# Splitting the last shared-expert hidden chunk into two token halves across PE, ACT and DVE

A Trainium2 kernel in raw Bass, reviewed for correctness before it was run.

## The reference

~~~python
import numpy as np
import jax
import jax.numpy as jnp
def _softmax(x, axis=-1):
    return jax.nn.softmax(x, axis=axis)
def _gelu(x):
    return jax.nn.gelu(x, approximate=True)
def _silu(x):
    return jax.nn.silu(x)
def _sigmoid(x):
    return jax.nn.sigmoid(x)
def _layernorm(x, axis=-1, eps=1e-05):
    m = jnp.mean(x, axis=axis, keepdims=True)
    v = jnp.var(x, axis=axis, keepdims=True)
    return (x - m) / jnp.sqrt(v + eps)
def _scatter_add(tgt, idx, src, axis=0):
    return tgt.at[idx].add(src)
def _segment_sum(src, seg, n):
    return jax.ops.segment_sum(src, seg, n)
kernel_name = 'mk_seq_preln_d1_jaxref_r8_56d71a'
def setup_inputs(seed: int=0):
    np.random.seed(seed)
    _w = jnp.asarray
    def _L0_attn_setup():
        import math
        import jax, jax.numpy as jnp
        import numpy as np
        B, T, H = (2, 256, 128)
        NH, WINDOW = (16, 32)
        HD = H // NH
        key = jax.random.key(seed)
        ks = jax.random.split(key, 4)
        x = jax.random.normal(ks[0], (B, T, H), dtype=jnp.float32)
        W_qkv = jax.random.normal(ks[1], (H, 3 * H), dtype=jnp.float32) * (1.0 / math.sqrt(H))
        b_qkv = jnp.zeros((3 * H,), dtype=jnp.float32)
        W_out = jax.random.normal(ks[2], (H, H), dtype=jnp.float32) * (1.0 / math.sqrt(H))
        b_out = jnp.zeros((H,), dtype=jnp.float32)
        return {'x': x, 'W_qkv': W_qkv, 'b_qkv': b_qkv, 'W_out': W_out, 'b_out': b_out}
    _L0_attn_in = _L0_attn_setup()
    def _L0_ffn_setup():
        import jax, jax.numpy as jnp
        import numpy as np
        DIM = 128
        HID = 512
        E = 8
        TOPK = 2
        ALPHA = 2.0
        B, T = (1, 256)
        DOWN_SCALE = 0.01
        key = jax.random.key(seed)
        ks = jax.random.split(key, 8)
        s = 1.0 / np.sqrt(DIM)
        sh = 1.0 / np.sqrt(HID)
        return {'x': jax.random.normal(ks[0], (B, T, DIM), jnp.float32), 'w_router': jax.random.uniform(ks[1], (DIM, E), jnp.float32, -s, s), 'w_up': jax.random.uniform(ks[2], (E - 1, DIM, HID), jnp.float32, -s, s), 'w_gate': jax.random.uniform(ks[3], (E - 1, DIM, HID), jnp.float32, -s, s), 'w_down': jax.random.normal(ks[4], (E - 1, HID, DIM), jnp.float32) * DOWN_SCALE, 'ws_up': jax.random.uniform(ks[5], (DIM, HID), jnp.float32, -s, s), 'ws_gate': jax.random.uniform(ks[6], (DIM, HID), jnp.float32, -s, s), 'ws_down': jax.random.normal(ks[7], (HID, DIM), jnp.float32) * DOWN_SCALE}
    _L0_ffn_in = _L0_ffn_setup()
    _d = {'L0_attn_x': _L0_attn_in['x'], 'L0_attn_W_qkv': _L0_attn_in['W_qkv'], 'L0_attn_b_qkv': _L0_attn_in['b_qkv'], 'L0_attn_W_out': _L0_attn_in['W_out'], 'L0_attn_b_out': _L0_attn_in['b_out'], 'L0_ffn_w_router': _L0_ffn_in['w_router'], 'L0_ffn_w_up': _L0_ffn_in['w_up'], 'L0_ffn_w_gate': _L0_ffn_in['w_gate'], 'L0_ffn_w_down': _L0_ffn_in['w_down'], 'L0_ffn_ws_up': _L0_ffn_in['ws_up'], 'L0_ffn_ws_gate': _L0_ffn_in['ws_gate'], 'L0_ffn_ws_down': _L0_ffn_in['ws_down']}
    _x0 = _d['L0_attn_x']
    _d['L0_attn_x'] = jax.random.normal(jax.random.fold_in(jax.random.key(seed), 1), (8, 512, 128), dtype=_x0.dtype)
    del _x0
    return _d
def reference(L0_attn_x, L0_attn_W_qkv, L0_attn_b_qkv, L0_attn_W_out, L0_attn_b_out, L0_ffn_w_router, L0_ffn_w_up, L0_ffn_w_gate, L0_ffn_w_down, L0_ffn_ws_up, L0_ffn_ws_gate, L0_ffn_ws_down):
    def _L0_attn_ref(x, W_qkv, b_qkv, W_out, b_out):
        import math
        import jax, jax.numpy as jnp
        import numpy as np
        B, T, H = (2, 256, 128)
        NH, WINDOW = (16, 32)
        HD = H // NH
        b, t, h = x.shape
        qkv = x @ W_qkv + b_qkv
        qkv = qkv.reshape(b, t, 3, NH, HD)
        qkv = jnp.transpose(qkv, (2, 0, 3, 1, 4))
        q, k, v = (qkv[0], qkv[1], qkv[2])
        scores = jnp.einsum('bnid,bnjd->bnij', q, k) / math.sqrt(HD)
        idx = jnp.arange(t)
        diff = idx[:, None] - idx[None, :]
        mask = (diff < 0) | (diff >= WINDOW)
        scores = jnp.where(mask[None, None], -jnp.inf, scores)
        attn = jax.nn.softmax(scores, axis=-1)
        out = jnp.einsum('bnij,bnjd->bnid', attn, v)
        out = jnp.transpose(out, (0, 2, 1, 3)).reshape(b, t, h)
        return out @ W_out + b_out
    def _L0_ffn_ref(x, w_router, w_up, w_gate, w_down, ws_up, ws_gate, ws_down):
        import jax, jax.numpy as jnp
        import numpy as np
        DIM = 128
        HID = 512
        E = 8
        TOPK = 2
        ALPHA = 2.0
        B, T = (1, 256)
        DOWN_SCALE = 0.01
        logits = x @ w_router
        probs = jax.nn.softmax(logits.astype(jnp.float32), axis=-1).astype(logits.dtype)
        topk_vals, topk_idx = jax.lax.top_k(probs, TOPK)
        up = jnp.einsum('btd,edh->ebth', x, w_up)
        gate = jax.nn.silu(jnp.einsum('btd,edh->ebth', x, w_gate))
        exp_out = jnp.einsum('ebth,ehd->ebtd', up * gate, w_down)
        out = jnp.zeros_like(x)
        eids = jnp.arange(E - 1)
        for i in range(TOPK - 1):
            idx_i = topk_idx[..., i]
            sel = (idx_i[None, :, :] == eids[:, None, None]).astype(x.dtype)
            gathered = jnp.einsum('ebt,ebtd->btd', sel, exp_out)
            out = out + ALPHA * topk_vals[..., i:i + 1] * gathered
        shared = x @ ws_up * jax.nn.silu(x @ ws_gate) @ ws_down
        return out + shared
    x = L0_attn_x
    x = x + _L0_attn_ref(_layernorm(x, axis=-1), L0_attn_W_qkv, L0_attn_b_qkv, L0_attn_W_out, L0_attn_b_out)
    x = x + _L0_ffn_ref(_layernorm(x, axis=-1), L0_ffn_w_router, L0_ffn_w_up, L0_ffn_w_gate, L0_ffn_w_down, L0_ffn_ws_up, L0_ffn_ws_gate, L0_ffn_ws_down)
    return x
_drawn_inputs = setup_inputs
def setup_inputs(seed=0):
    import zlib
    import numpy as np
    out = dict(_drawn_inputs(seed))
    spreads = {'L0_attn_b_qkv': (0.0, 0.1), 'L0_attn_b_out': (0.0, 0.1)}
    factors = {'L0_ffn_w_router': 3.015,
     'L0_ffn_w_up': 2.869,
     'L0_ffn_w_gate': 2.977,
     'L0_ffn_w_down': 2.875}
    for name, (base, spread) in spreads.items():
        noise = np.random.default_rng([zlib.crc32(name.encode()), seed]).standard_normal(out[name].shape)
        drawn = base * np.exp(spread * noise) if base else spread * noise
        out[name] = jnp.asarray(drawn.astype(out[name].dtype))
    for name, factor in factors.items():
        out[name] = (out[name] * factor).astype(out[name].dtype)
    return out
~~~

## The kernel before

This version passed the check below.

Parts that the change does not touch are left out, as marked.

~~~python
import itertools
import math
from contextlib import ExitStack
import concourse.bass as bass
from concourse import mybir
def windowed_attention_top1_moe_kernel(
    nc, x, w_qkv, b_qkv, w_out, b_out, w_router, w_up, w_gate, w_down, ws_up, ws_gate, ws_down, out
):
    f32, f32r, bf16 = mybir.dt.float32, mybir.dt.float32r, mybir.dt.bfloat16
    i32, u32 = mybir.dt.int32, mybir.dt.uint32
    ALU = mybir.AluOpType
    ACT = mybir.ActivationFunctionType
    AX = mybir.AxisListType
    B, T, D = x.shape
    P = 128
    NH, HD, WIN = 16, 8, 32
    BLK = 32
    NJ = P // BLK
    KEYS = 2 * BLK
    HPG = BLK // HD
    NG = NH // HPG
    TPB = T // P
    NT = B * TPB
    TPP = 2
    PPB = TPB // TPP
    NP = B * PPB
    HALVES = 2
    GPH = NG // HALVES
    HPB = TPP * HPG
    E = w_router.shape[1]
    NE = E - 1
    HID = w_up.shape[2]
    NC = HID // P
    SHARED = NE
    MT = (NT * P - NE) // P + NE
    TO_TILE = 1.5 * 2.0**23 * P
    GATE, TOKEN = D, D + 1
    ROW = D + 4
    LATE = 2
    WARM = 128
    FILL = 10
    PADS = 4
    RING = 4
    NOBODY = 2 * NT * P
    ALPHA, EPS = 2.0, 1e-5
    MASKED = -1e30
    SCALE = 1.0 / math.sqrt(HD)
    VW = HD + 1
    ctx = ExitStack()
    with ctx:
        place = {}
        def sb(name, shape, dt=f32):
            place[name] = nc.sbuf_base
            return ctx.enter_context(nc.sbuf_tensor(name, shape, dt))
        def sb_over(old, name, shape, dt=f32):
            return nc.alloc_sbuf_tensor_at(name, shape, dt, offset=place[old])
        def sem(name):
            return ctx.enter_context(nc.semaphore(name))
# ... lines 59 to 101 left out
        V = sb("V", [P, 2, TPB, NH, VW])
# ... lines 103 to 105 left out
        PT = sb("PT", [P, HALVES, GPH * HPB * KEYS])
        rden = sb("rden", [P, TPP, NH])
        On = sb("On", [P, TPP, D])
        OT = sb("OT", [P, TPP, D])
# ... lines 110 to 152 left out
        VD = (VD_even, VD_odd)
        K = sb_over("logit_d", "K", [P, T])
        sorted_rows = nc.dram_tensor("sorted_rows", [MT * P, 2 * ROW], f32, kind="Internal").ap()
        sorted_halves = sorted_rows.rearrange("t (a r) -> (t a) r", a=2)
        psS = ctx.enter_context(nc.psum_tensor("psS", [P, 2, 1024], f32))
        psG = psS[:, :, :].rearrange("p a (g c) -> p (a g) c", c=512)
        psO = ctx.enter_context(nc.psum_tensor("psO", [P, 2, 512], f32))
        psA = ctx.enter_context(nc.psum_tensor("psA", [P, 512], f32))
        psB = ctx.enter_context(nc.psum_tensor("psB", [P, 512], f32))
        OPC = 256
# ... lines 163 to 224 left out
        def _(sp):
# ... lines 226 to 229 left out
            sp.dma_start(wr_sb[:, 0:E], w_router).then_inc(wr_in, 16)
            sp.dma_start(up_sb[:, SHARED, :], ws_up).then_inc(shared_in[0], 16)
            sp.dma_start(gate_sb[:, SHARED, :], ws_gate).then_inc(shared_in[1], 16)
            sp.dma_start(
                down_sb[:, SHARED, :].rearrange("p (c d) -> p c d", d=D), ws_down.rearrange("(c p) d -> p c d", p=P)
            ).then_inc(shared_in[2], 16)
            def spread_values(n):
# ... lines 237 to 246 left out
                for j in range(NJ):
                    r = slice(j * BLK, (j + 1) * BLK)
                    sp.dma_start(wide[r, :, 1, j, :, :], from_v[r, :, :, :]).then_inc(done, 16)
                    if j > 0:
                        sp.dma_start(wide[r, :, 0, j, :, :], from_v[(j - 1) * BLK : j * BLK, :, :, :]).then_inc(done, 16)
                sp.dma_start(wide[0:BLK, 1:, 0, 0, :, :], from_v[P - BLK :, 0 : TPB - 1, :, :]).then_inc(done, 16)
            def load_down(e):
                sp.dma_start(
# ... lines 255 to 264 left out
            pad_runs = sorted_rows.rearrange("(p i) r -> p i r", p=P)
            def write_pads(lo, hi):
                sp.dma_start(pad_runs[:, lo:hi, :], pad_rows[:, 0 : hi - lo, :]).then_inc(pads_written, 16)
            spread_values(0)
            for n in range(1, B):
# ... lines 270 to 303 left out
        def _(pool):
# ... lines 305 to 323 left out
            make(pool.memset(block_mask[:, :], 0.0))
            def block_masks(lo, hi):
                for j in range(lo, hi):
                    m = block_mask[j * BLK : (j + 1) * BLK, :]
# ... lines 328 to 359 left out
            after["masks"] = made[0]
            def moments(lo, hi, seen, count):
                pool.wait_ge(seen, count)
                t = slice(lo, hi)
# ... lines 364 to 375 left out
                then(pool.tensor_tensor(ln_ve[:, t], ln_ve[:, t], ln_a[:, t], ALU.add))
            def deviations(lo, hi):
                t = slice(lo, hi)
                then(pool.tensor_tensor(rstd[:, t], ln_ve[:, t], power[:, 0:1].to_broadcast([P, hi - lo]), ALU.pow))
            def shifts(lo, hi, done):
                t = slice(lo, hi)
                pool.tensor_tensor(ln_b[:, t], mean[:, t], rstd[:, t], ALU.mult).then_inc(done, 1)
            def first_norm_of(lo, hi):
                moments(lo * TPB, hi * TPB, stats1_done, hi - 1)
                deviations(lo * TPB, hi * TPB)
# ... lines 386 to 408 left out
            split_done = [0, 0]
            def split_high(e, hi, whole, done):
                w = slice(e * HID, (e + 1) * HID)
                pool.tensor_copy(hi[:, w], whole[:, w]).then_inc(done, 1)
            def split_low(e, hi, whole, lo, done):
                w = slice(e * HID, (e + 1) * HID)
                split_done[0] += 2
                pool.wait_ge(done, split_done[0] - 1)
                pool.tensor_tensor(lo[:, w], whole[:, w], hi[:, w].bitcast(f32), ALU.subtract).then_inc(done, 1)
            def split(n, low):
                e = (SHARED, *range(NE), SHARED, *range(NE))[n]
# ... lines 420 to 448 left out
            def first_parts():
                pool.wait_ge(xn2T_ready, 1)
                pool.wait_ge(pv_done, (B - 1) * TPB + 1)
                pool.tensor_copy(xn2T_hi[:, 0:T], xn2T[:, 0:T]).then_inc(first_hi_ready, 1)
                pool.wait_ge(first_hi_ready, 1)
                pool.wait_ge(xt_done, B)
                pool.tensor_tensor(first_lo[:, :], xn2T[:, 0:T], xn2T_hi[:, 0:T].bitcast(f32), ALU.subtract).then_inc(
                    first_lo_ready, 1
                )
# ... lines 458 to 463 left out
            EARLY, SPLITS = 5 * PPB, PPB
# ... lines 465 to 512 left out
            make_pads()
            def last_deviations(lo, hi):
                t = slice(G2 + lo, G2 + hi)
                pool.wait_ge(aggregated, hi)
# ... lines 517 to 526 left out
            def scatter(g):
# ... lines 528 to 530 left out
                ).then_inc(x_scattered, 16)
            def scatter_half(g, half, done):
                n = g - (B - LATE) * TPB
                pool.indirect_dma_start(
                    out=sorted_halves, out_offset=bass.IndirectOffsetOnAxis(half_pos_u[:, half, n : n + 1], 0),
                    in_=rows[:, g, half, :], in_offset=None,
                ).then_inc(done, 16)
            pool.wait_ge(pads_written, 16 * -(-MT // PADS))
            pool.wait_ge(gates_ready, 1)
# ... lines 540 to 564 left out
        def _(act):
# ... lines 566 to 618 left out
            def evict_v(n, odd):
# ... lines 620 to 624 left out
                ).then_inc(v_ready, 1)
            def exponentials(p, half):
                act.wait_ge(shifted, p * HALVES + half + 1)
                if p > 0:
                    act.wait_ge(pt_done, (p - 1) * HALVES + half + 1)
                nc.scalar.activation(Pr[:, half, :], psS[:, half, :], ACT.Exp, scale=SCALE).then_inc(exp_done, 1)
            def evict_proj(p):
                act.wait_ge(op_done, p + 1)
# ... lines 633 to 650 left out
            def turned_batch(b):
                act.wait_ge(rows_turned, b + 1)
                act.wait_ge(s_done, HALVES * ((B - 1) * PPB if b < 4 else NP))
                bank = psO[:, 1, :] if b == B - 1 else psA[:, :]
                nc.scalar.copy(xn2T[:, b * T : (b + 1) * T], bank).then_inc(xn2T_ready, 1)
            def high_part(b):
                act.wait_ge(xn2T_ready, b + 1)
                act.wait_ge(pv_done, NT)
                nc.scalar.copy(xn2T_hi[:, b * T : (b + 1) * T], xn2T[:, b * T : (b + 1) * T]).then_inc(xn2T_hi_ready, 1)
            def pair(p):
                b, h = divmod(p, PPB)
# ... lines 662 to 695 left out
            evict_logits(0)
            def shared_silu(b, c, first=False):
                act.wait_ge(g_done, b * NC + (c + 1))
                if c >= 2 or not first:
                    act.wait_ge(h_done, b * NC + (c - 1))
                else:
                    act.wait_ge(pv_done, NT)
                nc.scalar.activation(sg[:, c % 2, :], psS[:, c % 2, 512:], ACT.Silu).then_inc(silu_done, 1)
            shared_silu(0, 0, first=True)
            normalise_rows(6, 2)
            shared_silu(0, 1, first=True)
            turned_batch(5)
            high_part(1)
            shared_silu(0, 2)
            turned_batch(6)
            shared_silu(0, 3)
            turned_batch(7)
            high_part(2)
            shared_silu(1, 0)
            evict_logits(1)
            high_part(3)
            for c in range(1, NC):
                shared_silu(1, c)
            for c in range(NC):
                shared_silu(2, c)
                if c == 0:
                    act.wait_ge(logit_d_ready, 2)
                    nc.scalar.activation(logit_e[:, :, :], logit_d[:, :, :], ACT.Exp).then_inc(logit_e_ready, 1)
                high_part(4 + c)
            for b in range(3, B - 1):
                for c in range(NC):
                    shared_silu(b, c)
            def turned_rows(i, r):
                act.wait_ge(xT_ready, i + 1)
                if r >= 2:
                    act.wait_ge(eu_done, i - 1)
                nc.scalar.copy(xsT[:, r % 2, 0, :], xT[:, r % 2, :]).then_inc(xsT_ready, 1)
            def expert_step(s, r, ug=True, ht=True, xt=True):
                if xt:
                    turned_rows(s + 1, r + 1)
                if ug:
                    act.wait_ge(eg_done, s + 1)
                    if r >= 2:
                        act.wait_ge(eh_done, s - 1)
                    else:
                        act.wait_ge(h_done, B * NC - 1 + r)
                    nc.scalar.activation(sg[:, r % 2, :], psS[:, r % 2, 512:], ACT.Silu).then_inc(esilu_done, 1)
                if ht:
                    act.wait_ge(ehT_done, s)
                    nc.scalar.copy(hsT[:, (r + 1) % 2, :], psO[:, (r + 1) % 2, :]).then_inc(ehT_ready, 1)
            for c in range(NC - 1):
                shared_silu(B - 1, c)
            turned_rows(0, 0)
            shared_silu(B - 1, NC - 1)
            expert_step(0, 0, ht=False)
            for s in range(1, MT - 1):
                expert_step(s, s)
            expert_step(MT - 1, MT - 1, xt=False)
            expert_step(MT, MT, ug=False, xt=False)
        @block.vector
        def _(dve):
            step = [0]
            def then(ins):
                step[0] += 1
                ins.then_inc(ln_step, 1)
                dve.wait_ge(ln_step, step[0])
            def input_stats(b, done):
                dve.wait_ge(x_in[b], 16)
                for g in range(b * TPB, (b + 1) * TPB):
                    last = nc.vector.bn_stats(stats[:, g, :], x_all[:, g, :])
                last.then_inc(done, 1)
            def find_max(p, half):
                s = psS[:, half, :].rearrange("q (h k) -> q h k", k=KEYS)
                dve.wait_ge(s_done, (p + 1) * HALVES if p > 0 else half + 1)
                if p > 0:
                    dve.wait_ge(shifted, (p - 1) * HALVES + half + 1)
                nc.vector.tensor_reduce(row_max[:, half, :], s, AX.X, ALU.max).then_inc(max_done, 1)
            nc.vector.memset(Kx[:, 0, :, 0:BLK], 0.0).then_inc(zeros_ready, 1)
            nc.vector.memset(VD_even[:, 0 : TPB // 2, :, :, :, :], 0.0).then_inc(VD_even_zero, 1)
            dve.wait_ge(filled, after["ident"])
            nc.vector.tensor_reduce(
                head_of[:, :], ident[:, :].rearrange("p (g d h) -> p h g d", g=NG, d=HD), AX.XY, ALU.add
            ).then_inc(head_of_ready, 1)
            nc.vector.memset(Kx[:, 1, 0 : HPG // 2, :], 0.0).then_inc(zeros_ready, 1)
            input_stats(0, first_in)
            dve.wait_ge(first_in, 1)
            for k in range(TPB):
                nc.vector.bn_aggr(last_mv[:, k, :], stats[:, k, :]).then_inc(first_aggregated, 1)
            t = slice(0, TPB)
            dve.wait_ge(first_rstd, 1)
            nc.vector.scalar_tensor_tensor(
                out=ln_b[:, t], in0=last_mv[:, :, 0], scalar=-1.0, in1=rstd[:, t], op0=ALU.mult, op1=ALU.mult
            ).then_inc(shift_ready, 1)
            for k in range(TPP, TPB):
                last = nc.vector.tensor_scalar(
                    xn[:, k, :], x_all[:, k, :], last_mv[:, k, 0:1], rstd[:, k : k + 1], ALU.subtract, ALU.mult
                )
            last.then_inc(first_normed, 1)
            dve.wait_ge(head_of_ready, 1)
            dve.wait_ge(bqkv_in, 16)
            dve.wait_ge(bqk_ready, 1)
            nc.vector.tensor_scalar(bk_of[:, :], head_of[:, :], bqk_sb[:, 1:2], None, ALU.mult).then_inc(bk_of_ready, 1)
            dve.wait_ge(filled, after["ones"])
            nc.vector.tensor_scalar(bv_wide[:, :], ones[:, 0:P], bqkv_sb[:, 2:3], None, ALU.mult).then_inc(
                bv_wide_ready, 1
            )
# ... lines 802 to 806 left out
            for h in range(HPG):
                last = nc.vector.tensor_scalar(
                    Kx[:, 0, h, BLK + T // 2 :], psO[:, 0, 0 : T // 2], head_of[:, h : h + 1], bk_of[:, h : h + 1], ALU.mult, ALU.add
                )
            last.then_inc(first_k_ready, 1)
# ... lines 812 to 817 left out
            input_stats(2, stats1_done)
            def turn_probs(p, half):
                dve.wait_ge(exp_done, p * HALVES + half + 1)
                if p > 0:
                    dve.wait_ge(pv_done, p * TPP)
                nc.vector.transpose(PT[:, half, :], Pr[:, half, :]).then_inc(pt_done, 1)
            def heads_sums(p):
                dve.wait_ge(pv_done, (p + 1) * TPP)
                o = psO[:, :, 0 : NH * VW].rearrange("q t (s v) -> q t s v", v=VW)
                nc.vector.reciprocal(rden[:, :, :], o[:, :, :, HD]).then_inc(rden_done, 1)
            def divide_heads(p):
                dve.wait_ge(rden_done, p + 1)
                for t in range(TPP):
                    o = psO[:, t, 0 : NH * VW].rearrange("q (h j v) -> q h j v", j=NJ, v=VW)
                    r = rden[:, t, :].rearrange("q (h j) -> q h j", j=NJ)
                    last = nc.vector.tensor_tensor(
                        On[:, t, :].rearrange("q (j h d) -> q h j d", j=NJ, d=HD), o[:, :, :, 0:HD],
                        r.unsqueeze(3).to_broadcast([P, NH // NJ, NJ, HD]), ALU.mult,
                    )
                last.then_inc(on_done, 1)
# ... lines 838 to 873 left out
            def last_residual():
# ... lines 875 to 879 left out
                for g in range(NT - TPP, NT):
                    moments(g)
            def normalise_last(lo, hi, n):
                dve.wait_ge(aggregated, hi)
                dve.wait_ge(last_rstd, n)
# ... lines 885 to 892 left out
            def low_parts(b):
                dve.wait_ge(xn2T_hi_ready, b)
                dve.wait_ge(wide_logits_done, 1 if b < 4 else 2)
                t = slice(b * T, (b + 1) * T)
                nc.vector.tensor_tensor(xn2T_lo[:, t], xn2T[:, t], xn2T_hi[:, t].bitcast(f32), ALU.subtract).then_inc(
                    xn2T_lo_ready, 1
                )
            def shared_hidden(b, c, first=False):
                dve.wait_ge(u_done, b * NC + (c + 1))
                dve.wait_ge(silu_done, b * NC + (c + 1))
                if not first:
                    dve.wait_ge(down_done, b)
                nc.vector.tensor_tensor(hT[:, c, :], psS[:, c % 2, 0:512], sg[:, c % 2, :], ALU.mult).then_inc(h_done, 1)
            def shared_residual(b):
                dve.wait_ge(down_done, b + 1)
                xb = x_all[:, bass.ds(b * TPB, TPB), :]
                nc.vector.tensor_tensor(
# ... lines 910 to 938 left out
            def gates():
                dve.wait_ge(logit_e_ready, 1)
                then(nc.vector.tensor_reduce(esum[:, :], logit_e[:, :, :], AX.X, ALU.add))
                then(nc.vector.reciprocal(esum[:, :], esum[:, :]))
                nc.vector.tensor_tensor(rows[:, :, 1, GATE], esum[:, :], has_expert[:, :], ALU.mult).then_inc(gates_ready, 1)
            flat = "p e g -> p (e g)"
            in_tile = psB[:, 0 : NE * NT]
# ... lines 946 to 958 left out
            def place_choices():
                then(nc.vector.tensor_tensor_scan(rows_end[:, :], ones[:, 0:NE], rows_of[:, :], 0.0, ALU.mult, ALU.add))
                then(nc.vector.tensor_tensor(shift[:, :], rows_end[:, :], rows_of[:, :], ALU.subtract))
                then(nc.vector.tensor_tensor(shift[:, :], shift[:, :], pos3[:, :, 0], ALU.subtract))
# ... lines 963 to 968 left out
            def place_tokens():
                then(nc.vector.tensor_tensor(
                    pos3[:, :, :], pos3[:, :, :], chosen[:, :, 0:NE].rearrange("p g e -> p e g"), ALU.mult
                ))
                then(nc.vector.tensor_reduce(pos[:, :], pos3[:, :, :].rearrange("p e g -> p g e"), AX.X, ALU.add))
                late = pos[:, (B - LATE) * TPB :]
                then(nc.vector.tensor_scalar(half_pos[:, 0, :], late, 2.0, None, ALU.mult))
                then(nc.vector.tensor_scalar(half_pos[:, 1, :], late, 2.0, 1.0, ALU.mult, ALU.add))
                then(nc.vector.tensor_copy(half_pos_u[:, :, :], half_pos[:, :, :]))
                nc.vector.tensor_copy(pos_u[:, :], pos[:, :]).then_inc(pos_ready, 1)
            def experts_of_tiles():
# ... lines 980 to 983 left out
                then(nc.vector.tensor_reduce(tile_e[:, :], past[:, :, :], AX.X, ALU.add))
                then(nc.vector.tensor_scalar(tile_e[:, :], tile_e[:, :], float(HID), None, ALU.mult))
                nc.vector.tensor_copy(tile_at[:, :], tile_e[:, :]).then_inc(tile_at_ready, 1)
            def expert_x(i, r):
# ... lines 988 to 996 left out
            aggregate(1)
            shared_hidden(0, 0, first=True)
            last_residual()
            aggregate(2)
            aggregate(3)
            dve.wait_ge(consts_ready, 1)
            shared_hidden(0, 1, first=True)
            normalise_last(0, TPP, 1)
            normalise_last(TPP, TPB, 2)
            shared_hidden(0, 2, first=True)
            find_largest(0)
            low_parts(1)
            shared_hidden(0, 3, first=True)
            low_parts(2)
            find_largest(1)
            dve.wait_ge(logit_d_ready, 2)
            choose_first()
            shared_hidden(1, 0)
            mark_choices()
            shared_residual(0)
            shared_hidden(1, 1)
            low_parts(3)
            count_choices()
            shared_hidden(1, 2)
            count_before()
            round_counts()
            shared_hidden(1, 3)
            place_choices()
            place_in_choices()
            place_tokens()
            shared_hidden(2, 0)
            shared_residual(1)
            gates()
            experts_of_tiles()
            for c in range(1, NC):
                shared_hidden(2, c)
                low_parts(3 + c)
            low_parts(B - 1)
            for b in range(3, B - 1):
                shared_hidden(b, 0)
                shared_residual(b - 1)
                for c in range(1, NC):
                    shared_hidden(b, c)
            shared_hidden(B - 1, 0)
            shared_residual(B - 2)
            for c in range(1, NC - 1):
                shared_hidden(B - 1, c)
            expert_x(0, 0)
            expert_low_parts(0, 0)
            expert_x(1, 1)
            shared_hidden(B - 1, NC - 1)
            expert_low_parts(1, 1)
            for k in range(TPB):
                xk = x_all[:, (B - 1) * TPB + k, :]
                dve.wait_ge(down_done, B - 1 + (k + 1))
                nc.vector.tensor_tensor(xk, xk, psO[:, k % 2, 0:D], ALU.add).then_inc(base_done, 1)
            def expert_step(s, r, ug=True, down=True, xt=True):
                if xt:
                    expert_low_parts(s + 1, r + 1)
                if ug:
                    dve.wait_ge(eu_done, s + 1)
                    dve.wait_ge(esilu_done, s + 1)
                    if r >= 2:
                        dve.wait_ge(ehT_done, s - 1)
                    nc.vector.tensor_tensor(hs[:, r % 2, :], psS[:, r % 2, 0:512], sg[:, r % 2, :], ALU.mult).then_inc(
                        eh_done, 1
                    )
                if ug and s + 2 < MT:
                    expert_x(s + 2, r + 2)
                if down:
                    q = (r - 2) % RING
                    dve.wait_ge(ey_done, s - 1)
                    dve.wait_ge(base_in[q], loads(s - 2, r - 2))
                    if r - 2 >= RING:
                        dve.wait_ge(written[q], loads(s - 2, r - 2) - 16)
                    nc.vector.scalar_tensor_tensor(
                        out=y[:, q, :], in0=psB[:, 0:D], scalar=base[:, q, GATE : GATE + 1], in1=base[:, q, 0:D],
                        op0=ALU.mult, op1=ALU.add,
                    ).then_inc(y_ready, 1)
            expert_step(0, 0, down=False, xt=False)
            for s in range(1, MT - 1):
                expert_step(s, s, down=s >= 2)
            expert_step(MT - 1, MT - 1, xt=False)
            expert_step(MT, MT, ug=False, xt=False)
            expert_step(MT + 1, MT + 1, ug=False, xt=False)
        @block.tensor
        def _(pe):
            mm = nc.tensor.matmul
            def turn_x(n, first=False):
                if first:
                    pe.wait_ge(first_normed, 1)
                pe.wait_ge(norm_done, n + 1)
                if not first:
                    pe.wait_ge(q_ready, n)
                for k in range(TPB):
                    last = nc.tensor.transpose(psA[:, k * P : (k + 1) * P], xn[:, k, :], ident[:, :])
                last.then_inc(xt_done, 1)
            def queries(n):
                pe.wait_ge(xnT_ready, n + 1)
                mm(psA[:, :], wqk_sb[:, 0, :], xnT[:, :], start=True, stop=True).then_inc(q_done, 1)
            def keys(n):
                pe.wait_ge(xnT_ready, n + 1)
                if n == 0:
                    mm(psB[:, 0 : T // 2], wqk_sb[:, 1, :], xnT[:, 0 : T // 2], start=True, stop=True)
                    mm(psO[:, 0, 0 : T // 2], wqk_sb[:, 1, :], xnT[:, T // 2 :], start=True, stop=True).then_inc(k_done, 1)
                    return
                if n >= 2:
                    pe.wait_ge(v_ready, n - 1)
                mm(psB[:, :], wqk_sb[:, 1, :], xnT[:, :], start=True, stop=True).then_inc(k_done, 1)
            def values(n):
                if n > 0:
                    pe.wait_ge(k_ready, n + 1)
                bank = psO[:, 1, :] if n == 0 else psB[:, :]
                for k in range(TPB):
                    w = slice(k * P, (k + 1) * P)
                    last = mm(bank[:, w], xnT[:, w], wqkv_sb[:, 2 * D :], start=True, stop=True)
                last.then_inc(v_done, 1)
            def scores(p, groups=range(NG)):
# ... lines 1115 to 1124 left out
                for j in range(NJ):
                    for g in groups:
                        r = slice(g * BLK, (g + 1) * BLK)
                        mm(
                            psG[j * BLK : (j + 1) * BLK, g, :], pick_h[r, :],
                            mask_h[r, 0 if h == 0 and j == 0 else 1, :, :],
                            start=True, stop=False, skip_group_check=True,
                        )
                for t in range(TPP):
                    for j in range(NJ):
                        at = (h * TPP + t) * P + j * BLK
                        for g in groups:
                            r = slice(g * BLK, (g + 1) * BLK)
                            last = mm(
                                psG[j * BLK : (j + 1) * BLK, g, t * HPG * KEYS : (t + 1) * HPG * KEYS],
# ... lines 1140 to 1142 left out
                last.then_inc(s_done, len(groups) // GPH)
            def shift_scores(p, half):
                pe.wait_ge(max_done, p * HALVES + half + 1)
                for n in range(GPH):
                    m = row_max[:, half, n * HPB : (n + 1) * HPB]
# ... lines 1148 to 1170 left out
            def project(p):
# ... lines 1172 to 1174 left out
                last.then_inc(op_done, 1)
            def keep_warm(bank, n):
                for _ in range(n):
                    mm(bank, ones_h[:, :], ones_h[:, :], start=True, stop=True)
# ... lines 1179 to 1182 left out
            pe.wait_ge(by_dim_ready, 1)
            mm(psB[:, 0:2], by_dim[:, :], bqkv_sb[:, 0:2], start=True, stop=True).then_inc(bqk_mm, 1)
            keep_warm(psS[:, 0, 0:P], 3 * WARM // 8)
            turn_x(0, first=True)
# ... lines 1187 to 1191 left out
            mm(psO[:, 1, 0:D], bv_wide[:, :], wout_sb[:, :], start=True, stop=False)
            mm(psO[:, 1, 0:D], ones[0:1, 0:P], bout_sb[0:1, :], start=False, stop=True).then_inc(bias_mm, 1)
            pe.wait_ge(bqk_ready, 1)
            keys(0)
# ... lines 1196 to 1240 left out
            def rank_tokens():
# ... lines 1242 to 1245 left out
                mm(psA[:, 0 : NE * NT], before_h[:, :], ch, start=True, stop=True)
                mm(psB[:, 0 : NE * NT], ones_h[:, :], ch, start=True, stop=True).then_inc(counted, 1)
            def shared_products(b, c, which, first, lower):
                t, w = bass.ds(b * T, T), slice(SHARED * HID + c * P, SHARED * HID + (c + 1) * P)
# ... lines 1250 to 1254 left out
                mm(bank, hi, first_lo[:, :] if first or lower else xn2T_lo[:, t], start=False, stop=False)
                mm(bank, hi, xn2T_hi[:, t], start=False, stop=True).then_inc(done, 1)
            def shared_gate(b, c, first=False, lower=False):
                if c >= 2 or not first:
                    pe.wait_ge(h_done, b * NC + (c - 1))
                else:
                    pe.wait_ge(exp_done, NT - 1 + c)
# ... lines 1262 to 1265 left out
                shared_products(b, c, "gate", first, lower)
            def shared_up(b, c, first=False, lower=False):
                shared_gate(b, c, first, lower)
                shared_products(b, c, "up", first, lower)
            def shared_down(b, first=False):
                pe.wait_ge(h_done, b * NC + NC)
                if first:
                    pe.wait_ge(xn2T_ready, B)
                else:
                    pe.wait_ge(base_done, b)
                for k in range(TPB):
                    if k == TPB // 2 and first:
                        turn_logits(1)
                    for c in range(NC):
                        last = mm(
                            psO[:, 1, k * D : (k + 1) * D], hT[:, c, k * P : (k + 1) * P],
                            down_sb[:, SHARED, c * D : (c + 1) * D], start=(c == 0), stop=(c == NC - 1),
                        )
                last.then_inc(down_done, 1)
            for p in range(NP):
                b, h = divmod(p, PPB)
# ... lines 1287 to 1314 left out
                    queries(n)
            route(0)
            pe.wait_ge(weights_split, 2 * E + 2)
            pe.wait_ge(shared_in[2], 16)
            shared_gate(0, 0, first=True)
            for t in range(TPP):
                weigh_values(NP - 1, t)
            shared_products(0, 0, "up", True, False)
            shared_gate(0, 1, first=True)
            project(NP - 1)
            shared_products(0, 1, "up", True, False)
            turn_rows(5)
            turn_logits(0)
            shared_up(0, 2, lower=True)
            turn_rows(6)
            shared_up(0, 3, lower=True)
            turn_rows(7)
            shared_up(1, 0)
            route(1)
            shared_down(0, first=True)
            shared_up(1, 1)
            shared_up(1, 2)
            rank_tokens()
            shared_up(1, 3)
            for b in range(2, B - 1):
                shared_up(b, 0)
                shared_down(b - 1)
                for c in range(1, NC):
                    shared_up(b, c)
            shared_up(B - 1, 0)
            shared_down(B - 2)
            for c in range(1, NC - 1):
                shared_up(B - 1, c)
            down_flat = down_sb[:, :, :].rearrange("p e h -> p (e h)")
            def weights_of(i):
                _, starts = nc.values_load_multi_w_load_instructions(
                    tile_at[0:1, i : i + 1], engines=[mybir.EngineType.PE], min_val=0, max_val=(NE - 1) * HID
                )
                return list(starts)
            def expert_gate(s, r, start):
                w, x_hi, x_lo = bass.ds(start, HID), xsT[:, r % 2, 0, :], xsT[:, r % 2, 1, :]
                pe.wait_ge(xsT_lo_ready, s + 1)
                if r >= 2:
                    pe.wait_ge(eh_done, s - 1)
                else:
                    pe.wait_ge(h_done, B * NC - 1 + r)
                mm(psS[:, r % 2, 512:], x_lo, gate_hi[:, w], start=True, stop=False)
                mm(psS[:, r % 2, 512:], x_hi, gate_lo[:, w], start=False, stop=False)
                mm(psS[:, r % 2, 512:], x_hi, gate_hi[:, w], start=False, stop=True).then_inc(eg_done, 1)
            def expert_up(s, r, start):
                w, x_hi, x_lo = bass.ds(start, HID), xsT[:, r % 2, 0, :], xsT[:, r % 2, 1, :]
                mm(psS[:, r % 2, 0:512], x_lo, up_hi[:, w], start=True, stop=False)
                mm(psS[:, r % 2, 0:512], x_hi, up_lo[:, w], start=False, stop=False)
                mm(psS[:, r % 2, 0:512], x_hi, up_hi[:, w], start=False, stop=True).then_inc(eu_done, 1)
            def expert_turn(s, r):
                pe.wait_ge(eh_done, s + 1)
                for c in range(NC):
                    hidden = slice(c * P, (c + 1) * P)
                    last = nc.tensor.transpose(psO[:, r % 2, hidden], hs[:, r % 2, hidden], ident[:, :])
                last.then_inc(ehT_done, 1)
            def expert_down(s, r, start):
                pe.wait_ge(ehT_ready, s + 1)
                if r >= 1:
                    pe.wait_ge(y_ready, s)
                for c in range(NC):
                    last = mm(
                        psB[:, 0:D], hsT[:, r % 2, c * P : (c + 1) * P], down_flat[:, bass.ds(start + c * D, D)],
                        start=(c == 0), stop=(c == NC - 1),
                    )
                last.then_inc(ey_done, 1)
            pe.wait_ge(weights_split, 4 * E)
            pe.wait_ge(experts_in[2], 16 * NE)
            pe.wait_ge(tile_at_ready, 1)
            shared_up(B - 1, NC - 1)
            at = dict(enumerate(weights_of(0)))
            expert_gate(0, 0, at[0])
            pe.wait_ge(h_done, B * NC)
            for k in range(TPB):
                pe.wait_ge(base_done, B - 1 + max(k - 1, 0))
                for c in range(NC):
                    last = mm(
                        psO[:, k % 2, 0:D], hT[:, c, k * P : (k + 1) * P], down_sb[:, SHARED, c * D : (c + 1) * D],
                        start=(c == 0), stop=(c == NC - 1),
                    )
                last.then_inc(down_done, 1)
            expert_up(0, 0, at[0])
            [at[1]] = weights_of(1)
            for s in range(1, MT):
                expert_gate(s, s, at[s])
                expert_up(s, s, at[s])
                if s + 1 < MT:
                    [at[s + 1]] = weights_of(s + 1)
                expert_turn(s - 1, s - 1)
                if s >= 2:
                    expert_down(s - 2, s - 2, at.pop(s - 2))
            expert_down(MT - 2, MT - 2, at[MT - 2])
            expert_turn(MT - 1, MT - 1)
            expert_down(MT - 1, MT - 1, at[MT - 1])
_INS = [
    "L0_attn_x", "L0_attn_W_qkv", "L0_attn_b_qkv", "L0_attn_W_out", "L0_attn_b_out", "L0_ffn_w_router",
    "L0_ffn_w_up", "L0_ffn_w_gate", "L0_ffn_w_down", "L0_ffn_ws_up", "L0_ffn_ws_gate", "L0_ffn_ws_down",
]
def kernel(**inputs):
    import concourse.bacc as bacc
    import numpy as np
    from concourse.bass_utils import run_bass_kernel_spmd
    nc = bacc.Bacc("TRN2", target_bir_lowering=False, num_devices=1)
    arrays, args = {}, []
    for name in _INS:
        a = np.ascontiguousarray(inputs[name])
        arrays[f"in_{name}"] = a
        args.append(nc.dram_tensor(f"in_{name}", a.shape, mybir.dt.from_np(a.dtype), kind="ExternalInput").ap())
    x = arrays["in_L0_attn_x"]
    args.append(nc.dram_tensor("out", x.shape, mybir.dt.from_np(x.dtype), kind="ExternalOutput").ap())
    windowed_attention_top1_moe_kernel(nc, *args)
    return run_bass_kernel_spmd(nc, [arrays], core_ids=[0]).results[0]["out"]
~~~

## The change

The last hidden chunk of the shared expert in the last batch sits on the path between the shared phase and the expert phase. The change cuts that chunk into two halves of 256 tokens, so that Silu, the gating multiply and the first down-projection tiles can begin once half of the columns are ready. Gate and up products are issued per half, each half increments `g_done`, `u_done`, `silu_done` and `h_done` once, and the down projection of token tiles 0 and 1 waits only for the first half. The later thresholds on `h_done` are raised by one to match the extra increment.

~~~diff
--- before.py
+++ after.py
@@ -737,17 +737,23 @@
                     act.wait_ge(eg_done, s + 1)
                     if r >= 2:
                         act.wait_ge(eh_done, s - 1)
                     else:
-                        act.wait_ge(h_done, B * NC - 1 + r)
+                        act.wait_ge(h_done, B * NC - 1 + 2 * r)
                     nc.scalar.activation(sg[:, r % 2, :], psS[:, r % 2, 512:], ACT.Silu).then_inc(esilu_done, 1)
                 if ht:
                     act.wait_ge(ehT_done, s)
                     nc.scalar.copy(hsT[:, (r + 1) % 2, :], psO[:, (r + 1) % 2, :]).then_inc(ehT_ready, 1)
             for c in range(NC - 1):
                 shared_silu(B - 1, c)
             turned_rows(0, 0)
-            shared_silu(B - 1, NC - 1)
+            for half in range(2):
+                w = slice(half * T // 2, (half + 1) * T // 2)
+                act.wait_ge(g_done, B * NC + half)
+                act.wait_ge(h_done, B * NC - 2)
+                nc.scalar.activation(
+                    sg[:, (NC - 1) % 2, w], psS[:, (NC - 1) % 2, 512 + half * T // 2 : 512 + (half + 1) * T // 2], ACT.Silu
+                ).then_inc(silu_done, 1)
             expert_step(0, 0, ht=False)
             for s in range(1, MT - 1):
                 expert_step(s, s)
             expert_step(MT - 1, MT - 1, xt=False)
@@ -1043,9 +1049,16 @@
                 shared_hidden(B - 1, c)
             expert_x(0, 0)
             expert_low_parts(0, 0)
             expert_x(1, 1)
-            shared_hidden(B - 1, NC - 1)
+            for half in range(2):
+                w = slice(half * T // 2, (half + 1) * T // 2)
+                dve.wait_ge(u_done, B * NC + half)
+                dve.wait_ge(silu_done, B * NC + half)
+                dve.wait_ge(down_done, B - 1)
+                nc.vector.tensor_tensor(
+                    hT[:, NC - 1, w], psS[:, (NC - 1) % 2, w], sg[:, (NC - 1) % 2, w], ALU.mult
+                ).then_inc(h_done, 1)
             expert_low_parts(1, 1)
             for k in range(TPB):
                 xk = x_all[:, (B - 1) * TPB + k, :]
                 dve.wait_ge(down_done, B - 1 + (k + 1))
@@ -1356,9 +1369,9 @@
                 pe.wait_ge(xsT_lo_ready, s + 1)
                 if r >= 2:
                     pe.wait_ge(eh_done, s - 1)
                 else:
-                    pe.wait_ge(h_done, B * NC - 1 + r)
+                    pe.wait_ge(h_done, B * NC - 1 + 2 * r)
                 mm(psS[:, r % 2, 512:], x_lo, gate_hi[:, w], start=True, stop=False)
                 mm(psS[:, r % 2, 512:], x_hi, gate_lo[:, w], start=False, stop=False)
                 mm(psS[:, r % 2, 512:], x_hi, gate_hi[:, w], start=False, stop=True).then_inc(eg_done, 1)
             def expert_up(s, r, start):
@@ -1384,13 +1397,21 @@
                 last.then_inc(ey_done, 1)
             pe.wait_ge(weights_split, 4 * E)
             pe.wait_ge(experts_in[2], 16 * NE)
             pe.wait_ge(tile_at_ready, 1)
-            shared_up(B - 1, NC - 1)
+            pe.wait_ge(h_done, B * NC - 2)
+            for half in range(2):
+                t = slice((B - 1) * T + half * T // 2, (B - 1) * T + (half + 1) * T // 2)
+                w = slice(SHARED * HID + (NC - 1) * P, SHARED * HID + NC * P)
+                for at_bank, hi, lo, done in ((512, gate_hi, gate_lo, g_done), (0, up_hi, up_lo, u_done)):
+                    bank = psS[:, (NC - 1) % 2, at_bank + half * T // 2 : at_bank + (half + 1) * T // 2]
+                    mm(bank, lo[:, w], xn2T_hi[:, t], start=True, stop=False)
+                    mm(bank, hi[:, w], xn2T_lo[:, t], start=False, stop=False)
+                    mm(bank, hi[:, w], xn2T_hi[:, t], start=False, stop=True).then_inc(done, 1)
             at = dict(enumerate(weights_of(0)))
             expert_gate(0, 0, at[0])
-            pe.wait_ge(h_done, B * NC)
             for k in range(TPB):
+                pe.wait_ge(h_done, B * NC + k // 2)
                 pe.wait_ge(base_done, B - 1 + max(k - 1, 0))
                 for c in range(NC):
                     last = mm(
                         psO[:, k % 2, 0:D], hT[:, c, k * P : (k + 1) * P], down_sb[:, SHARED, c * D : (c + 1) * D],
~~~

## The check

The check is the build for the chip, then a run in the instruction-level simulator with its race detector on. The run must end, and the outputs must be finite and agree with the reference within bounds. The ways it can end:

A. it passes
B. a data race: two accesses to the same memory (SBUF, PSUM or DRAM) that nothing orders, a PSUM bank conflict among them
C. a semaphore race: a wait that different increments can meet, or an increment or clear that is not ordered with a wait and can change what the wait sees
D. deadlock or hang: instructions wait on each other for ever, whether the build finds the cycle, the simulator stops, or the run times out
E. NaN or inf turns up in an output or on the way
F. wrong values: finite, but they differ from the reference by more than the check allows
G. a read of memory that was never written or still holds another tile's data, or an access out of bounds
H. the build refuses the kernel: no space, an operand or instruction that the hardware rules do not allow, or a check of the builder such as low-precision accumulation
I. the chip stops the program with an error

## The review, before the run

Constants: B=8, NC=4, T=512, TPB=4, MT=38, so `B * NC` is 32. Before the split chunk, each of `g_done`, `u_done`, `silu_done` and `h_done` has reached 31.

**PSUM banks of the split chunk (least trusted).** `psS` is `[P, 2, 1024]` in f32, so `psS[:, 1, 512:]` is one full 2 KiB bank for gate and `psS[:, 1, 0:512]` is one for up. Both halves of gate share the first bank and both halves of up share the second. PE runs gate half 0, up half 0, gate half 1, up half 1. Its only bank-reuse wait, `pe.wait_ge(h_done, B * NC - 2)`, stands before the loop.

ACT starts half 0 on `act.wait_ge(g_done, B * NC + half)`, which is 32 and is met by gate half 0. It then reads `psS[:, 1, 512:768]`. PE may meanwhile write gate half 1 into `psS[:, 1, 768:1024]`. No PE wait on `silu_done` or on a later `h_done` orders the two.

The same holds for DVE. On `u_done` 32 and `silu_done` 32 it reads `psS[:, 1, 0:256]`, while PE may write up half 1 into `psS[:, 1, 256:512]`.

The columns are disjoint, but bank and partitions are the same. The Trainium skill's PSUM page says that two engines on one bank and quadrant at once collide even at disjoint columns, and that guards must go by bank. A rough estimate puts the half-0 Silu at about 360 ns, close to the time of the three up matmuls of half 0. Any separation would be luck of timing rather than ordering.

The visible old code avoids this pattern. `keys(0)` puts its two halves in `psB` and `psO`. The final down loop alternates `psO[:, k % 2, 0:D]` and waits on `base_done`. The old chunk signalled only after writing its whole bank.

**Accumulation bits.** Each half's three-matmul group closes before the next `start=True` in that bank. The second start clears bits and leaves the data, so half 0's values survive. Safe.

**Counts.**
- The halves take all four semaphores to 32 and 33. The waits `B * NC + half` match.
- `h_done` 30 covers the previous use of `sg[:, 1]` and `psS[:, 1]`, by chunk (7,1). It equals the old threshold.
- `B * NC - 1 + 2 * r` gives 31 for r=0, which is chunk (7,2), and 33 for r=1, which is both halves. This is right on ACT and on PE.
- `h_done` at `B * NC + k // 2` gives 32 for k=0,1 and 33 for k=2,3. This matches the `hT` columns that each tile reads.

**SBUF.** `dve.wait_ge(down_done, B - 1)` keeps the `hT[:, 3, :]` writes behind `shared_down(6)`. DVE writing columns 256:512 while PE reads 0:256 is disjoint in SBUF. `sg` halves are ordered by `silu_done`.

**Inputs.** PE already used `xn2T_hi` and `xn2T_lo` of batch 7 in `shared_up(B - 1, 0)`, so dropping the helper loses no first wait. The weight slices follow `SHARED * HID`, as in the split helpers.

**Deadlock.** `expert_gate(0, 0)` needs `xsT_lo_ready` 1, which comes from DVE work before the halves, and `h_done` 31. PE issues both halves without waiting on their consumers, so no cycle appears.

**Shapes and numerics.** Each matmul is `[128, 256]` inside one bank. The three visible products are lo·hi, hi·lo and hi·hi, and no rounding changes.

**Not visible.** A left-out wait on `h_done` 32 meaning "all done" would now be early. None appears in the code shown.

The counts and SBUF orders close, but the bank sharing does not. It is a PSUM bank conflict between PE and ACT, and again between PE and DVE.

Chances: A 0.20, B 0.72, C 0.02, D 0.01, E 0.005, F 0.015, G 0.01, H 0.01, I 0.01.

Forecast: B.

## The result

The version failed with a data race.

~~~text
PsumBankConflict: PSUM bank conflict (core 0): Activation READ(psS) and the earlier PE WRITE(psS) both use PSUM bank 3, partitions 0-31, and nothing orders them: the earlier instruction is PE instruction #2441 and engine Activation is only synchronized with PE instructions through #2435. Two engines may not access one 2048-byte PSUM bank within the same 32-partition quadrant at the same time, reads included and whether or not their bytes overlap (here partitions 0-127 on PE and 0-127 on Activation): the bank is one single-ported RAM per partition and the hardware does not arbitrate. On trn2 the NEFF runs to completion and NRT reports TRAINIUM_NC_ERROR_TYPE_PSUM_COLLISION (NRT_EXEC_COMPLETED_WITH_ERR, code 1004), a colliding read can return corrupted data and a colliding Activation or DVE write is mostly dropped; measured for every pairing of a PE write, an Activation read or write and a DVE read or write in one block, clean across quadrants and across banks. Order the two with a semaphore wait, or put them on different banks. (neuron-cc's scheduler fences such pairs, in a pass concourse does not run; Tile serializes the accesses to each PSUM bank.)
Prior Instruction I-5743 :  PE Matmult out=[dt.float32@psS_set+1792:[[2048, 128], [1, 256]]] in=[dt.float32r@xn2T_hi_52_set+3840:[[4096, 128], [1, 256]], dt.float32r@gate_hi_set+3968:[[4096, 128], [1, 128]]] start_tensor_calc=False stop_tensor_calc=True tile_size=(128, 128) tile_position=(0, 0)  update:S[g_done]++1
Current Instruction I-1568 : ACT Activation wait:S[h_done]>=30 out=[dt.float32@PT_set+512:[[2048, 128], [1, 256]]] in=[dt.float32@psS_set+1536:[[2048, 128], [1, 256]], 0, 1, 0] func=ActivationFunctionType.Silu  update:S[silu_done]++1
~~~

## The repair

A later version passed the same check. Against the failing version:

~~~diff
--- before.py
+++ after.py
@@ -732,33 +732,32 @@
                 nc.scalar.copy(xsT[:, r % 2, 0, :], xT[:, r % 2, :]).then_inc(xsT_ready, 1)
             def expert_step(s, r, ug=True, ht=True, xt=True):
                 if xt:
                     turned_rows(s + 1, r + 1)
                 if ug:
                     act.wait_ge(eg_done, s + 1)
                     if r >= 2:
                         act.wait_ge(eh_done, s - 1)
                     else:
-                        act.wait_ge(h_done, B * NC - 1 + 2 * r)
+                        act.wait_ge(h_done, B * NC - 1 + r)
                     nc.scalar.activation(sg[:, r % 2, :], psS[:, r % 2, 512:], ACT.Silu).then_inc(esilu_done, 1)
                 if ht:
                     act.wait_ge(ehT_done, s)
                     nc.scalar.copy(hsT[:, (r + 1) % 2, :], psO[:, (r + 1) % 2, :]).then_inc(ehT_ready, 1)
             for c in range(NC - 1):
                 shared_silu(B - 1, c)
             turned_rows(0, 0)
             for half in range(2):
                 w = slice(half * T // 2, (half + 1) * T // 2)
                 act.wait_ge(g_done, B * NC + half)
                 act.wait_ge(h_done, B * NC - 2)
-                nc.scalar.activation(
-                    sg[:, (NC - 1) % 2, w], psS[:, (NC - 1) % 2, 512 + half * T // 2 : 512 + (half + 1) * T // 2], ACT.Silu
-                ).then_inc(silu_done, 1)
+                bank = psA if half else psS[:, (NC - 1) % 2, 512:]
+                nc.scalar.activation(sg[:, (NC - 1) % 2, w], bank[:, 0 : T // 2], ACT.Silu).then_inc(silu_done, 1)
             expert_step(0, 0, ht=False)
             for s in range(1, MT - 1):
                 expert_step(s, s)
             expert_step(MT - 1, MT - 1, xt=False)
             expert_step(MT, MT, ug=False, xt=False)
         @block.vector
         def _(dve):
             step = [0]
             def then(ins):
@@ -1049,20 +1048,21 @@
                 shared_hidden(B - 1, c)
             expert_x(0, 0)
             expert_low_parts(0, 0)
             expert_x(1, 1)
             for half in range(2):
                 w = slice(half * T // 2, (half + 1) * T // 2)
                 dve.wait_ge(u_done, B * NC + half)
                 dve.wait_ge(silu_done, B * NC + half)
                 dve.wait_ge(down_done, B - 1)
+                bank = psB if half else psS[:, (NC - 1) % 2, 0:512]
                 nc.vector.tensor_tensor(
-                    hT[:, NC - 1, w], psS[:, (NC - 1) % 2, w], sg[:, (NC - 1) % 2, w], ALU.mult
+                    hT[:, NC - 1, w], bank[:, 0 : T // 2], sg[:, (NC - 1) % 2, w], ALU.mult
                 ).then_inc(h_done, 1)
             expert_low_parts(1, 1)
             for k in range(TPB):
                 xk = x_all[:, (B - 1) * TPB + k, :]
                 dve.wait_ge(down_done, B - 1 + (k + 1))
                 nc.vector.tensor_tensor(xk, xk, psO[:, k % 2, 0:D], ALU.add).then_inc(base_done, 1)
             def expert_step(s, r, ug=True, down=True, xt=True):
                 if xt:
                     expert_low_parts(s + 1, r + 1)
@@ -1364,19 +1364,19 @@
                     tile_at[0:1, i : i + 1], engines=[mybir.EngineType.PE], min_val=0, max_val=(NE - 1) * HID
                 )
                 return list(starts)
             def expert_gate(s, r, start):
                 w, x_hi, x_lo = bass.ds(start, HID), xsT[:, r % 2, 0, :], xsT[:, r % 2, 1, :]
                 pe.wait_ge(xsT_lo_ready, s + 1)
                 if r >= 2:
                     pe.wait_ge(eh_done, s - 1)
                 else:
-                    pe.wait_ge(h_done, B * NC - 1 + 2 * r)
+                    pe.wait_ge(h_done, B * NC - 1 + r)
                 mm(psS[:, r % 2, 512:], x_lo, gate_hi[:, w], start=True, stop=False)
                 mm(psS[:, r % 2, 512:], x_hi, gate_lo[:, w], start=False, stop=False)
                 mm(psS[:, r % 2, 512:], x_hi, gate_hi[:, w], start=False, stop=True).then_inc(eg_done, 1)
             def expert_up(s, r, start):
                 w, x_hi, x_lo = bass.ds(start, HID), xsT[:, r % 2, 0, :], xsT[:, r % 2, 1, :]
                 mm(psS[:, r % 2, 0:512], x_lo, up_hi[:, w], start=True, stop=False)
                 mm(psS[:, r % 2, 0:512], x_hi, up_lo[:, w], start=False, stop=False)
                 mm(psS[:, r % 2, 0:512], x_hi, up_hi[:, w], start=False, stop=True).then_inc(eu_done, 1)
             def expert_turn(s, r):
@@ -1396,23 +1396,24 @@
                     )
                 last.then_inc(ey_done, 1)
             pe.wait_ge(weights_split, 4 * E)
             pe.wait_ge(experts_in[2], 16 * NE)
             pe.wait_ge(tile_at_ready, 1)
             pe.wait_ge(h_done, B * NC - 2)
             for half in range(2):
                 t = slice((B - 1) * T + half * T // 2, (B - 1) * T + (half + 1) * T // 2)
                 w = slice(SHARED * HID + (NC - 1) * P, SHARED * HID + NC * P)
-                for at_bank, hi, lo, done in ((512, gate_hi, gate_lo, g_done), (0, up_hi, up_lo, u_done)):
-                    bank = psS[:, (NC - 1) % 2, at_bank + half * T // 2 : at_bank + (half + 1) * T // 2]
-                    mm(bank, lo[:, w], xn2T_hi[:, t], start=True, stop=False)
-                    mm(bank, hi[:, w], xn2T_lo[:, t], start=False, stop=False)
-                    mm(bank, hi[:, w], xn2T_hi[:, t], start=False, stop=True).then_inc(done, 1)
+                gates_at = psA if half else psS[:, (NC - 1) % 2, 512:]
+                ups_at = psB if half else psS[:, (NC - 1) % 2, 0:512]
+                for bank, hi, lo, done in ((gates_at, gate_hi, gate_lo, g_done), (ups_at, up_hi, up_lo, u_done)):
+                    mm(bank[:, 0 : T // 2], lo[:, w], xn2T_hi[:, t], start=True, stop=False)
+                    mm(bank[:, 0 : T // 2], hi[:, w], xn2T_lo[:, t], start=False, stop=False)
+                    mm(bank[:, 0 : T // 2], hi[:, w], xn2T_hi[:, t], start=False, stop=True).then_inc(done, 1)
             at = dict(enumerate(weights_of(0)))
             expert_gate(0, 0, at[0])
             for k in range(TPB):
                 pe.wait_ge(h_done, B * NC + k // 2)
                 pe.wait_ge(base_done, B - 1 + max(k - 1, 0))
                 for c in range(NC):
                     last = mm(
                         psO[:, k % 2, 0:D], hT[:, c, k * P : (k + 1) * P], down_sb[:, SHARED, c * D : (c + 1) * D],
                         start=(c == 0), stop=(c == NC - 1),
~~~

## Which parts matter

Each of these was run through the same check:

- only the part of the repair at lines 741 to 741 (from `act.wait_ge(h_done, B * NC - 1 + 2 * r)`) of the failing version: failed with a data race, as before
- only the part of the repair at lines 753 to 755 (from `nc.scalar.activation(`) of the failing version: failed with a data race, as before
- only the part of the repair at lines 1058 to 1059 (from `nc.vector.tensor_tensor(`) of the failing version: failed with a data race, as before
- only the part of the repair at lines 1373 to 1373 (from `pe.wait_ge(h_done, B * NC - 1 + 2 * r)`) of the failing version: failed with a data race, as before
- only the part of the repair at lines 1405 to 1409 (from `for at_bank, hi, lo, done in ((512, gate_hi, gate_lo, g_done), (0, up_`) of the failing version: passed the check

## Why

The fault is that both halves of the last chunk live in the same PSUM banks. In `psS`, with a row of 2048 floats and banks of 512, `psS[:, 1, 512:]` is elements 1536 to 2047, which is bank 3. PE puts gate half 0 at 1536 and gate half 1 at 1792. `psS[:, 1, 0:512]` is bank 2 and takes up half 0 and up half 1 in the same way.

The only reuse wait on PE, `pe.wait_ge(h_done, B * NC - 2)`, stands before the loop. PE then issues three matmuls each for gate half 0, up half 0, gate half 1 and up half 1. ACT starts its first half on `act.wait_ge(g_done, B * NC + half)`, which is 32 and is met by the last matmul of gate half 0. Nothing orders that read with gate half 1.

The message gives these instructions. The PE write at `psS_set+1792` reads `xn2T_hi` at 3840 = 7·512 + 256 and `gate_hi` at 3968 = 7·512 + 3·128. With `start_tensor_calc=False stop_tensor_calc=True` it is the third matmul of gate half 1. The ACT read at `psS_set+1536`, 256 wide, is half 0. ACT is synchronised through PE #2435 and the write is #2441. The six instructions after #2435 fit three for up half 0 and three for gate half 1, so #2435 is the matmul that raised `g_done` to 32.

DVE has the same pattern in bank 2: it reads up half 0 on `u_done` 32 while up half 1 may be written. The tool stopped at the ACT pair, so no run shows this one separately.

The repair puts half 1 in other banks: gate in `psA`, up in `psB`. Once PE no longer writes half 1 into banks 2 and 3, half 0 has nothing to conflict with. The run of lines 1405 to 1409 alone shows that this removes the report. Lines 753 to 755 alone and 1058 to 1059 alone leave PE writing the shared banks, and both failed as before.

That passing part is not a working kernel by the code. With it alone, ACT and DVE still read half 1 from `psS[:, 1, 768:1024]` and `psS[:, 1, 256:512]`. Those columns last held chunk 1 of batch 7, which uses the same `c % 2` banks. `hT[:, 3, 256:512]` would then repeat chunk 1's hidden values, and the shared output of tokens 256 to 511 of batch 7 would be wrong. The check passed, so the deviation lay within its bounds. This is read from the code; no run printed the values. The small factor 0.01 on `ws_down` may explain it.

So the cure is lines 1405 to 1409 together with 753 to 755 and 1058 to 1059, which make the readers follow the data. These three parts without the rest were not run as a set.

Lines 741 and 1373 have no part in the race, and each alone failed as before. They return the threshold for r = 1 from 33 to 32. The bank move alone would not permit this on ACT, because half 1 still uses `sg[:, 1, 256:512]`. It is safe because PE has already waited for `h_done` 33 in the down loop before it issues `expert_gate(1, 1)`, and ACT waits for `eg_done` 2, which that gate raises.

The evidence does not settle whether the two accesses overlapped in time in the simulator; the report rests on missing order.

## On a chip

It can do harm on a chip: the Trainium skill's PSUM page reports that a PE write and a ScalarE or VectorE read on one bank and quadrant, disjoint columns included, raise error 1004 and mostly return wrong data to the reader when they overlap in time. The tool message names the same code and says that a colliding read can return corrupted data. Whether the two accesses really overlap in this kernel on a chip was not run.

## The review in hindsight

The review chose B and named the failing pair, ACT reading `psS[:, 1, 512:768]` while PE may write gate half 1 into `psS[:, 1, 768:1024]`. The deciding step was to map both halves to banks rather than to columns, and then to look for a PE wait between the halves: "Its only bank-reuse wait, `pe.wait_ge(h_done, B * NC - 2)`, stands before the loop." It then applied the rule that guards go by bank.

It also refused to let the rough timing estimate count as order, which matches a report based on missing synchronisation. The message bears out part of its counts: the reported wait on `h_done` is the expected 30, and ACT is synchronised through the matmul that raised `g_done` to 32. The repair keeps the `B * NC + half` waits on `g_done`, `u_done` and `silu_done`, and it passed. The DVE pair it predicted as well is not confirmed separately by any run. No real flaw shows.

## What to carry to other kernels

When a producer's output is cut into pieces so that a consumer can start early, check that the pieces lie in different PSUM banks or that a wait orders the next write behind the previous read. Disjoint columns of one bank are not enough between two engines. When the producer's bank is moved, move every reader too: here the producer's part alone passed the check, although by the code the readers still took old values for half of the columns.
